# NaN guard on the edge attention scores: mask and predicated copy replaced by one compare-and-multiply

A Trainium2 kernel in raw Bass, reviewed for correctness before it was run.

## The reference

~~~python
import numpy as np
import jax
import jax.numpy as jnp
def _softmax(x, axis=-1):
    return jax.nn.softmax(x, axis=axis)
def _gelu(x):
    return jax.nn.gelu(x, approximate=True)
def _silu(x):
    return jax.nn.silu(x)
def _sigmoid(x):
    return jax.nn.sigmoid(x)
def _layernorm(x, axis=-1, eps=1e-05):
    m = jnp.mean(x, axis=axis, keepdims=True)
    v = jnp.var(x, axis=axis, keepdims=True)
    return (x - m) / jnp.sqrt(v + eps)
def _scatter_add(tgt, idx, src, axis=0):
    return tgt.at[idx].add(src)
def _segment_sum(src, seg, n):
    return jax.ops.segment_sum(src, seg, n)
kernel_name = 'mk_gnn_preln_d1_gnn_r32_bf7e59'
def setup_inputs(seed: int=0):
    np.random.seed(seed)
    _w = jnp.asarray
    def _rec_inputs():
        import jax
        import jax.numpy as jnp
        _gk = jax.random.key(seed)
        x = -0.000202 + 1 * jax.random.normal(jax.random.fold_in(_gk, 1), (3125, 128), jnp.float32)
        _s = jax.random.randint(jax.random.fold_in(_gk, 2), (50000,), 0, 3125, jnp.int32)
        _d = jax.random.randint(jax.random.fold_in(_gk, 3), (50000,), 0, 3125, jnp.int32)
        _loop = jnp.arange(3125, dtype=jnp.int32)
        src = jnp.concatenate([_s, _d, _loop])
        dst = jnp.concatenate([_d, _s, _loop])
        _o = jnp.argsort(dst, stable=True)
        src = src[_o]
        dst = dst[_o]
        return (x, src, dst)
    x, src, dst = _rec_inputs()
    def _L0_gnn_setup():
        import jax, jax.numpy as jnp
        import numpy as np
        N, E, D, H, L, FF = (50000, 15625, 128, 8, 2, 512)
        HD = D // H
        def _layernorm(x, g, b):
            mu = jnp.mean(x, axis=-1, keepdims=True)
            var = jnp.mean(jnp.square(x - mu), axis=-1, keepdims=True)
            return (x - mu) * jax.lax.rsqrt(var + 1e-05) * g + b
        def _forward(edge_index, x, Wq, bq, Wk, bk, Wv, bv, Wo, bo, Wpos, bpos, Wdeg, bdeg, ln1_g, ln1_b, ln2_g, ln2_b, W1, b1, W2, b2):
            n = x.shape[0]
            loops = jnp.arange(n, dtype=edge_index.dtype)
            src = jnp.concatenate([edge_index[0], loops])
            dst = jnp.concatenate([edge_index[1], loops])
            scale = np.float32(np.sqrt(HD))
            for l in range(L):
                xn = _layernorm(x, ln1_g[l], ln1_b[l])
                deg = jax.ops.segment_sum(jnp.ones_like(src, dtype=x.dtype), src, num_segments=n)
                deg = (deg - deg.mean()) / (jnp.std(deg, ddof=1) + 1e-06)
                pos = xn @ Wpos[l] + bpos[l] + deg[:, None] * Wdeg[l][0] + bdeg[l]
                xp = xn + pos
                q = (xp @ Wq[l] + bq[l]).reshape(n, H, HD)
                k = (xp @ Wk[l] + bk[l]).reshape(n, H, HD)
                v = (xp @ Wv[l] + bv[l]).reshape(n, H, HD)
                att = jnp.einsum('ehd,ehd->eh', q[dst], k[src]) / scale
                att = jnp.nan_to_num(jnp.clip(att, -50.0, 50.0), nan=0.0, posinf=50.0, neginf=-50.0)
                m = jax.ops.segment_max(att, dst, num_segments=n)
                ex = jnp.exp(att - m[dst])
                s = jax.ops.segment_sum(ex, dst, num_segments=n)
                alpha = ex / (s[dst] + 1e-16)
                msg = (v[src] * alpha[:, :, None]).reshape(-1, D)
                aggr = jax.ops.segment_sum(msg, dst, num_segments=n)
                x = x + (aggr @ Wo[l] + bo[l])
                h = jax.nn.gelu(_layernorm(x, ln2_g[l], ln2_b[l]) @ W1[l] + b1[l], approximate=False)
                x = x + (h @ W2[l] + b2[l])
            return x
        key = jax.random.key(seed)
        ks = jax.random.split(key, 16)
        inp = {'x': jax.random.normal(ks[0], (N, D), jnp.float32), 'edge_index': jax.random.randint(ks[1], (2, E), 0, N, jnp.int32)}
        def w(k, shape, fan_in):
            return jax.random.normal(k, shape, jnp.float32) / np.float32(np.sqrt(fan_in))
        inp['Wq'] = w(ks[2], (L, D, D), D)
        inp['Wk'] = w(ks[3], (L, D, D), D)
        inp['Wv'] = w(ks[4], (L, D, D), D)
        inp['Wo'] = w(ks[5], (L, D, D), D)
        inp['Wpos'] = w(ks[6], (L, D, D), D)
        inp['Wdeg'] = w(ks[7], (L, 1, D), 1)
        inp['W1'] = w(ks[8], (L, D, FF), D)
        inp['W2'] = w(ks[9], (L, FF, D), FF)
        for name, shape in [('bq', (L, D)), ('bk', (L, D)), ('bv', (L, D)), ('bo', (L, D)), ('bpos', (L, D)), ('bdeg', (L, D)), ('ln1_b', (L, D)), ('ln2_b', (L, D)), ('b1', (L, FF)), ('b2', (L, D))]:
            inp[name] = jnp.zeros(shape, jnp.float32)
        inp['ln1_g'] = jnp.ones((L, D), jnp.float32)
        inp['ln2_g'] = jnp.ones((L, D), jnp.float32)
        return inp
    _L0_gnn_all = _L0_gnn_setup()
    _L0_gnn_in = {k: v for k, v in _L0_gnn_all.items() if k in ('Wq', 'bq', 'Wk', 'bk', 'Wv', 'bv', 'Wo', 'bo', 'Wpos', 'bpos', 'Wdeg', 'bdeg', 'ln1_g', 'ln1_b', 'ln2_g', 'ln2_b', 'W1', 'b1', 'W2', 'b2')}
    del _L0_gnn_all
    return {'x': x, 'src': src, 'dst': dst, 'L0_gnn_Wq': _L0_gnn_in['Wq'], 'L0_gnn_bq': _L0_gnn_in['bq'], 'L0_gnn_Wk': _L0_gnn_in['Wk'], 'L0_gnn_bk': _L0_gnn_in['bk'], 'L0_gnn_Wv': _L0_gnn_in['Wv'], 'L0_gnn_bv': _L0_gnn_in['bv'], 'L0_gnn_Wo': _L0_gnn_in['Wo'], 'L0_gnn_bo': _L0_gnn_in['bo'], 'L0_gnn_Wpos': _L0_gnn_in['Wpos'], 'L0_gnn_bpos': _L0_gnn_in['bpos'], 'L0_gnn_Wdeg': _L0_gnn_in['Wdeg'], 'L0_gnn_bdeg': _L0_gnn_in['bdeg'], 'L0_gnn_ln1_g': _L0_gnn_in['ln1_g'], 'L0_gnn_ln1_b': _L0_gnn_in['ln1_b'], 'L0_gnn_ln2_g': _L0_gnn_in['ln2_g'], 'L0_gnn_ln2_b': _L0_gnn_in['ln2_b'], 'L0_gnn_W1': _L0_gnn_in['W1'], 'L0_gnn_b1': _L0_gnn_in['b1'], 'L0_gnn_W2': _L0_gnn_in['W2'], 'L0_gnn_b2': _L0_gnn_in['b2']}
def reference(x, src, dst, L0_gnn_Wq, L0_gnn_bq, L0_gnn_Wk, L0_gnn_bk, L0_gnn_Wv, L0_gnn_bv, L0_gnn_Wo, L0_gnn_bo, L0_gnn_Wpos, L0_gnn_bpos, L0_gnn_Wdeg, L0_gnn_bdeg, L0_gnn_ln1_g, L0_gnn_ln1_b, L0_gnn_ln2_g, L0_gnn_ln2_b, L0_gnn_W1, L0_gnn_b1, L0_gnn_W2, L0_gnn_b2):
    import jax
    import jax.numpy as jnp
    def _L0_gnn_ref(x, edge_index, Wq, bq, Wk, bk, Wv, bv, Wo, bo, Wpos, bpos, Wdeg, bdeg, ln1_g, ln1_b, ln2_g, ln2_b, W1, b1, W2, b2):
        import jax, jax.numpy as jnp
        import numpy as np
        N, E, D, H, L, FF = (50000, 15625, 128, 8, 2, 512)
        HD = D // H
        def _layernorm(x, g, b):
            mu = jnp.mean(x, axis=-1, keepdims=True)
            var = jnp.mean(jnp.square(x - mu), axis=-1, keepdims=True)
            return (x - mu) * jax.lax.rsqrt(var + 1e-05) * g + b
        def _forward(edge_index, x, Wq, bq, Wk, bk, Wv, bv, Wo, bo, Wpos, bpos, Wdeg, bdeg, ln1_g, ln1_b, ln2_g, ln2_b, W1, b1, W2, b2):
            n = x.shape[0]
            loops = jnp.arange(n, dtype=edge_index.dtype)
            src = jnp.concatenate([edge_index[0], loops])
            dst = jnp.concatenate([edge_index[1], loops])
            scale = np.float32(np.sqrt(HD))
            for l in range(L):
                xn = _layernorm(x, ln1_g[l], ln1_b[l])
                deg = jax.ops.segment_sum(jnp.ones_like(src, dtype=x.dtype), src, num_segments=n)
                deg = (deg - deg.mean()) / (jnp.std(deg, ddof=1) + 1e-06)
                pos = xn @ Wpos[l] + bpos[l] + deg[:, None] * Wdeg[l][0] + bdeg[l]
                xp = xn + pos
                q = (xp @ Wq[l] + bq[l]).reshape(n, H, HD)
                k = (xp @ Wk[l] + bk[l]).reshape(n, H, HD)
                v = (xp @ Wv[l] + bv[l]).reshape(n, H, HD)
                att = jnp.einsum('ehd,ehd->eh', q[dst], k[src]) / scale
                att = jnp.nan_to_num(jnp.clip(att, -50.0, 50.0), nan=0.0, posinf=50.0, neginf=-50.0)
                m = jax.ops.segment_max(att, dst, num_segments=n)
                ex = jnp.exp(att - m[dst])
                s = jax.ops.segment_sum(ex, dst, num_segments=n)
                alpha = ex / (s[dst] + 1e-16)
                msg = (v[src] * alpha[:, :, None]).reshape(-1, D)
                aggr = jax.ops.segment_sum(msg, dst, num_segments=n)
                x = x + (aggr @ Wo[l] + bo[l])
                h = jax.nn.gelu(_layernorm(x, ln2_g[l], ln2_b[l]) @ W1[l] + b1[l], approximate=False)
                x = x + (h @ W2[l] + b2[l])
            return x
        return _forward(edge_index, x, Wq, bq, Wk, bk, Wv, bv, Wo, bo, Wpos, bpos, Wdeg, bdeg, ln1_g, ln1_b, ln2_g, ln2_b, W1, b1, W2, b2)
    edge_index = jnp.stack([src, dst])
    h = jnp.maximum(_layernorm(x, axis=-1), 0.0)
    x = x + _L0_gnn_ref(h, edge_index, L0_gnn_Wq, L0_gnn_bq, L0_gnn_Wk, L0_gnn_bk, L0_gnn_Wv, L0_gnn_bv, L0_gnn_Wo, L0_gnn_bo, L0_gnn_Wpos, L0_gnn_bpos, L0_gnn_Wdeg, L0_gnn_bdeg, L0_gnn_ln1_g, L0_gnn_ln1_b, L0_gnn_ln2_g, L0_gnn_ln2_b, L0_gnn_W1, L0_gnn_b1, L0_gnn_W2, L0_gnn_b2)
    return x
_drawn_inputs = setup_inputs
def setup_inputs(seed=0):
    import zlib
    import numpy as np
    out = dict(_drawn_inputs(seed))
    spreads = {'L0_gnn_bq': (0.0, 0.1),
     'L0_gnn_bk': (0.0, 0.1),
     'L0_gnn_bv': (0.0, 0.1),
     'L0_gnn_bo': (0.0, 0.1),
     'L0_gnn_bpos': (0.0, 0.1),
     'L0_gnn_bdeg': (0.0, 0.1),
     'L0_gnn_ln1_g': (1.0, 0.2),
     'L0_gnn_ln1_b': (0.0, 0.1),
     'L0_gnn_ln2_g': (1.0, 0.2),
     'L0_gnn_ln2_b': (0.0, 0.1),
     'L0_gnn_b1': (0.0, 0.1),
     'L0_gnn_b2': (0.0, 0.1)}
    factors = {}
    for name, (base, spread) in spreads.items():
        noise = np.random.default_rng([zlib.crc32(name.encode()), seed]).standard_normal(out[name].shape)
        drawn = base * np.exp(spread * noise) if base else spread * noise
        out[name] = jnp.asarray(drawn.astype(out[name].dtype))
    for name, factor in factors.items():
        out[name] = (out[name] * factor).astype(out[name].dtype)
    return out
~~~

## The kernel before

This version passed the check below.

Parts that the change does not touch are left out, as marked.

~~~python
from contextlib import ExitStack
import numpy as np
import concourse.bass as bass
from concourse import mybir
F32 = mybir.dt.float32
BF16 = mybir.dt.bfloat16
I32 = mybir.dt.int32
U32 = mybir.dt.uint32
U8 = mybir.dt.uint8
ALU = mybir.AluOpType
ACT = mybir.ActivationFunctionType
AX = mybir.AxisListType.X
ENG = mybir.EngineType
P = 128
N, D, H, L, FF = 3125, 128, 8, 2, 512
HD = D // H
E = 103125
BLOCKS = -(-N // P)
NP = BLOCKS * P
TAIL = N - (BLOCKS - 1) * P
TILES = -(-E // P)
G = 4
RING = 8
OH = 8
OHT = 4
SEAMS = BLOCKS - 1
SEAM_GROUPS = SEAMS // G
MAIN_GROUPS = -(-(TILES - SEAMS) // G)
GROUPS = SEAM_GROUPS + MAIN_GROUPS
MAIN = MAIN_GROUPS * G
TILES_P = SEAMS + MAIN
HOTS = 2 * SEAM_GROUPS + MAIN_GROUPS
ROW_END, ROW_BEGIN, ROW_MAIN = 0, 32, 32 + SEAMS
SC = -(-(ROW_MAIN + MAIN) // P)
TC = -(-TILES_P // P)
BODY = 4
BODIES = HOTS // BODY
REL_BUFS = 3
FC = FF // P
COUNT_CONSTS = 2
HIST_CONSTS = 3
STEP_CONSTS = 12
CONSTS = 27
KV = 2 * D
AGG = D + H
LO = 64
HI = NP // LO
PAIR = 2
RANKED = BLOCKS - 1
CHUNK_SIZES = (3, 3, 3, 3, 3, 3, 3, 2, 2)
CHUNKS = [(sum(CHUNK_SIZES[:c]), size) for c, size in enumerate(CHUNK_SIZES)]
NCH = len(CHUNKS)
CB = max(CHUNK_SIZES)
def ready(c):
    last = CHUNKS[c][0] + CHUNKS[c][1]
    return GROUPS if last == BLOCKS else SEAM_GROUPS - (-(last * (MAIN - 2) // RANKED) // G)
READY = [ready(c) for c in range(NCH)]
BASE = [r + 1 for r in READY]
HT = 52
HSTEPS = -(-TILES // HT)
HP = HT // PAIR
HE = HSTEPS * HT
W_POS, W_QKV, W_O, W_1, W_2 = 0, D, 4 * D, 5 * D, 5 * D + FF
W_COLS = W_2 + FC * D
V_G1, V_B1, V_G2, V_B2, V_POS, V_DEG, V_FF = range(W_COLS, W_COLS + 7)
V_WDEG = V_FF + FC
V_ROWS = V_WDEG + 1
R_QKV, R_O, R_2, RC = 0, 3, 4, 5
W_ALL = V_ROWS + RC
PARTS = 3
X_LOADS, X_BLOCKS = 5, 5
NAT = [(b, min(4, BLOCKS - b)) for b in range(0, BLOCKS, 4)]
NATS = len(NAT)
KV_PAIRS = [(b, min(2, BLOCKS - b)) for b in range(0, BLOCKS, 2)]
KV_EARLY = 4
KV_ORDER = [k for i in range(KV_EARLY) for k in (i, KV_EARLY + i)] + list(range(2 * KV_EARLY, len(KV_PAIRS)))
HALVES = [(0, 12), (12, BLOCKS)]
ROW_GROUPS = [24 + 17 * i for i in range(11)]
ROWS_A_SLOT = 8
ROW_SLOTS = -(-P // ROWS_A_SLOT)
ROW_TILE = G - 1
ROW_PARTS = 4
DVE_NORM, DVE_O, DVE_LN2, DVE_Y, DVE_LN1, DVE_QKV, DVE_SCORES, DVE_LOOP = 0, 2, 4, 9, 11, 13, 15, 17
PE_OUT, PE_O, PE_LN2, PE_FF, PE_Y, PE_LN1, PE_QKV = 1, 2, 5, 6, 8, 12, 13
ACT_OUT, ACT_STD2, ACT_LN2, ACT_FF, ACT_STD1, ACT_LN1, ACT_Q, ACT_LOOP = 1, 3, 5, 6, 10, 12, 15, 16
SP_OUT, SP_TABLE = 10, 15
SP_LOOP1, DVE_LOOP1_SCORES, ACT_LOOP1, DVE_LOOP1 = -6, 0, 0, 2
def loop1_slot(c):
    return 24 + 7 * c
SLOTS = BASE[-1] + DVE_LOOP + 1
LATE = NCH - 2
LATE_DVE = {DVE_LN2: -5, DVE_Y: 1, DVE_LN1: 5, DVE_QKV: 12, DVE_SCORES: 13, DVE_LOOP: 15}
LATE_PE = {PE_LN2: -4, PE_FF: -3, PE_FF + 1: -2, PE_Y: -1, PE_LN1: 5, PE_QKV: 9}
LATE_ACT = {ACT_STD2: -6, ACT_LN2: -4, ACT_FF: -3, ACT_FF + 1: -2, ACT_STD1: 2, ACT_LN1: 5, ACT_Q: 13, ACT_LOOP: 14}
LATE_SP = {SP_OUT: 6, SP_TABLE: 13}
DVE_NEXT, ACT_NEXT = 6, (12, 16)
# ... lines 97 to 107 left out
PICK_GROUPS = [36 + 27 * i for i in range(7)]
PICKS = 2
PICK_AHEAD = BLOCKS + 3
# ... lines 111 to 170 left out
    for c in range(NATS):
        use(0, c, "q", (1, 4, 5, 6, 7, 3)[c % 6])
    for l in range(1, L):
        use(0, l, "u", 4)
        use(0, l, "fold", 5)
    for phase in range(1, L + 1):
        for s in range(SLOTS):
            for c in range(NCH):
                a, b = (4, 6) if c == NCH - 1 else (3, 1) if c == NCH - 2 else (1, 3)
                at = s - BASE[c]
                if at == PE_OUT:
                    use(phase, c, "out", a)
                elif at == PE_O:
                    use(phase, c, "o", b)
                elif at == PE_LN2:
                    use(phase, c, "ln2", a)
                elif at in (PE_FF, PE_FF + 1):
                    use(phase, c, f"f{2 * (at - PE_FF)}", 5 if c == NCH - 1 and at > PE_FF else b)
                    use(phase, c, f"f{2 * (at - PE_FF) + 1}", 7 if c == NCH - 1 and at > PE_FF else a)
                elif at == PE_Y:
                    use(phase, c, "y", b)
                if phase < L:
                    if at == PE_LN1:
                        use(phase, c, "ln1", a)
                    elif at == PE_QKV and c == NCH - 1:
                        use(phase, c, "p0", 5)
                        use(phase, c, "p1", 7)
                        use(phase, c, "pq", b)
                    elif at == PE_QKV:
                        use(phase, c, "p0", a)
                        use(phase, c, "p1", b)
                    elif at == PE_QKV + 1 and CHUNKS[c][1] == 3:
                        use(phase, c, "p2", a)
    return turns
TURN = turn_numbers()
def build(nc, x_in, src_flat, src_tiles, dst_tiles, dst_last, weights, out):
    with ExitStack() as ctx:
        def sb(name, shape, dt=F32):
            return ctx.enter_context(nc.sbuf_tensor(name, shape, dt))
        def sem(name):
            return ctx.enter_context(nc.semaphore(name))
        bank = [ctx.enter_context(nc.psum_tensor(f"bank{i}", [P, 512], F32)) for i in range(8)]
        kv_table = [nc.dram_tensor(f"kv_table{l}", [NP, KV], F32, kind="Internal").ap() for l in range(L)]
        pick_table = nc.dram_tensor("pick_table", [len(PICK_GROUPS), PICKS * P], F32, kind="Internal").ap()
        rel_table = nc.dram_tensor("rel_table", [SC * P, P], BF16, kind="Internal").ap()
        iota_free = sb("iota_free", [P, P])
        ones = sb("ones", [P, P])
        ones3 = sb("ones3", [PARTS, P], BF16)
        ident = sb("ident", [P, P])
        eps = sb("eps", [P, 1])
        minus_p = sb("minus_p", [P, 1])
        plus_p = sb("plus_p", [P, 1])
        zeros = sb("zeros", [P, G * H])
        valid = sb("valid", [P, BLOCKS])
        w = [sb(f"w{l}", [P, W_ALL]) for l in range(L)]
        bias_col = sb("bias_col", [P, L, RC])
        bias_bf = sb("bias_bf", [P, PARTS, L, RC], BF16)
        bias_f = sb("bias_f", [P, PARTS * L * RC])
        bias_parts = sb("bias_parts", [PARTS * L * RC, D], BF16)
        bias3 = sb("bias3", [PARTS, L * RC, D], BF16)
        u_deg = sb("u_deg", [P, L, 3 * D])
        kv_bias = sb("kv_bias", [P, KV])
        pos_bias = sb("pos_bias", [P, L])
        x = sb("x", [P, BLOCKS, D])
        xn = sb("xn", [P, 2, CB, D])
        xnT = sb("xnT", [P, 2, CB * P])
        qkv = sb("qkv", [P, 2, CB, 3 * D])
        hT = sb("hT", [P, FC, CB * P])
        q = sb("q", [P, BLOCKS, D])
        agg = sb("agg", [P, BLOCKS, AGG])
        loops = sb("loops", [P, BLOCKS, AGG])
        loop_kv = sb("loop_kv", [P, 2, CB, KV])
        x_nat = sb("x_nat", [P, BLOCKS, D])
        stats = sb("stats", [P, BLOCKS, 6])
        mv = sb("mv", [P, BLOCKS, 2])
        std = sb("std", [P, BLOCKS])
        rstd = sb("rstd", [P, BLOCKS])
        shift = sb("shift", [P, BLOCKS])
        x_sums = sb("x_sums", [P, 2, BLOCKS])
        loop_att = sb("loop_att", [P, BLOCKS * H])
        loop_nan = sb("loop_nan", [P, BLOCKS * H], U8)
        rsum = sb("rsum", [P, BLOCKS, H])
        rel = sb("rel", [P, SC * P])
        srcidx = sb("srcidx", [P, SC * P], U32)
        rankrow = sb("rankrow", [1, SC * P], I32)
        relT = sb("relT", [P, REL_BUFS, BODY, G * P], BF16)
        apart = sb("apart", [P, G * P], BF16)
        kvr = sb("kvr", [P, RING, G, KV])
        kv_rows = sb("kv_rows", [P, 2, KV])
        pick_src = sb("pick_src", [P, PICKS * P])
        pick_kv = sb("pick_kv", [P, 2, KV])
        pick_apart = sb("pick_apart", [P, PICKS * P], BF16)
        pick_hot = sb("pick_hot", [P, 2, PICKS * P])
        minus_node = sb("minus_node", [P, BLOCKS])
        row_src = sb("row_src", [ROW_PARTS, -(-len(ROW_GROUPS) // ROW_PARTS), P], I32)
        onehot = sb("onehot", [P, OH, G, P])
        onehotT = sb("onehotT", [P, OHT, G, P])
        prod = sb("prod", [P, G, D])
        att = sb("att", [P, 2, G * H])
        attc = sb("attc", [P, 2, G * H])
        attnan = sb("attnan", [P, 2, G * H], U8)
        msg = sb("msg", [P, 2, G, AGG])
        last_i = sb("last_i", [P, TC], I32)
        last_f = sb("last_f", [P, TC])
        thr = sb("thr", [P, BLOCKS - 1])
        count = sb("count", [P, BLOCKS - 1])
        first = sb("first", [P, BLOCKS + 1])
        number = sb("number", [P, BLOCKS])
        pinned = sb("pinned", [P, BLOCKS])
        size = sb("size", [P, BLOCKS])
        key = sb("key", [P, BLOCKS])
        keydiag = sb("keydiag", [BLOCKS, BLOCKS])
        keycol = sb("keycol", [BLOCKS, 1])
        sizecol = sb("sizecol", [BLOCKS, 1])
        larger = sb("larger", [BLOCKS, 2, BLOCKS])
        after = sb("after", [BLOCKS, 1])
        backward = sb("backward", [BLOCKS, BLOCKS])
        placed = sb("placed", [BLOCKS, BLOCKS])
        begin = sb("begin", [P, BLOCKS])
        end = sb("end", [P, BLOCKS])
        ahead = sb("ahead", [P, BLOCKS])
        seam_of = sb("seam_of", [P, 2, BLOCKS])
        seam_tile = sb("seam_tile", [P, 2, BLOCKS])
        main_no = sb("main_no", [P, SC])
        permrow = sb("permrow", [1, BLOCKS], I32)
        stepno = sb("stepno", [P, SC])
        steprank = sb("steprank", [P, SC])
        stepblock = sb("stepblock", [P, SC])
        block128 = sb("block128", [P, SC])
        tile_f = sb("tile_f", [P, SC])
        tileno = sb("tileno", [P, SC], U32)
        rankT = sb("rankT", [SC, P], I32)
        blockrank = sb("blockrank", [1, BLOCKS], I32)
        deg = sb("deg", [P, 2, BLOCKS])
        degsq = sb("degsq", [P, BLOCKS])
        degsum = sb("degsum", [P, 1])
        degstd = sb("degstd", [P, 1])
        spare = onehot[:].rearrange("p o g c -> p (o g c)")
        below = spare[:, 0:(BLOCKS - 1) * TC].rearrange("p (b c) -> p b c", c=TC)
        ended, inside = (spare[:, P + k * SC * BLOCKS:P + (k + 1) * SC * BLOCKS].rearrange("p (c b) -> p c b", b=BLOCKS) for k in (1, 2))
        blockno = spare[0:BLOCKS, 6 * P:7 * P]
        src_nat = qkv[:].rearrange("p u b c -> p (u b c)")[:, 0:HE].bitcast(I32)
        spare = agg[:].rearrange("p b c -> p (b c)")
        low_i = spare[:, 0:HE].bitcast(I32)
        high_i = spare[:, HE:2 * HE].bitcast(I32)
        xn_nat = spare[:, 0:NP].rearrange("p (b c) -> p b c", c=D)
        spare = loops[:].rearrange("p b c -> p (b c)")
        xnT_nat = spare[:, 0:NP]
        x_raw = spare[:, 0:NP].rearrange("p (b c) -> p b c", c=D)
        x0 = x_nat
        spare = q[:].rearrange("p b c -> p (b c)")
        low, high = (spare[:, k * HE // 2:(k + 1) * HE // 2].bitcast(BF16) for k in range(2))
        spare = spare[:, HE:HE + 2 * SC * P]
        step_dst, step_src = (spare[:, k * SC * P:(k + 1) * SC * P].bitcast(I32) for k in range(2))
# ... lines 325 to 337 left out
        counts = spare[:, 4 * D:4 * D + HI]
        halves = spare[:, 5 * D:5 * D + 3 * LO]
        degT = xn[0:BLOCKS, 0, 0, :]
        kv_nat = [(0, 16, onehot[:].rearrange("p o g c -> p (o g c)")), (16, 24, kv_rest), (24, BLOCKS, xn[:, 1, :, :].rearrange("p b c -> p (b c)"))]
# ... lines 342 to 444 left out
        s_clip = sem("s_clip")
        s_attc = sem("s_attc")
        s_ex = sem("s_ex")
        s_den = sem("s_den")
# ... lines 449 to 610 left out
                k = l * len(ROW_GROUPS) + i
                if part == 0:
                    if i == 0:
                        table_done(l)
                    if k >= 2:
                        sp.wait_ge(s_msg, (k - 2) // len(ROW_GROUPS) * GROUPS + ROW_GROUPS[(k - 2) % len(ROW_GROUPS)] + 1)
                p0, p1 = part * ROWS_A_SLOT, min(P, (part + 1) * ROWS_A_SLOT)
                nodes = nc.values_load_multi_w_load_instructions(row_src[i % ROW_PARTS:i % ROW_PARTS + 1, i // ROW_PARTS, p0:p1], engines=(ENG.SP,), min_val=0, max_val=NP - 1,
                                                                 skip_runtime_bounds_check_because="the number of a node")[1]
                for p, node in zip(range(p0, p1), nodes):
                    sp.dma_start(kv_rows[p:p + 1, k % 2, :], kv_table[l][bass.ds(node, 1), :]).then_inc(s_kv_rows[k % 2], 16)
            for l in range(L):
                for s in range(SLOTS):
                    for body in range(REL_BUFS, L * BODIES):
                        if s < GROUPS and group_of((body - REL_BUFS + 1) * BODY - 1) - 1 == l * GROUPS + s:
                            rel_rows(body)
                    for i, g in enumerate(ROW_GROUPS):
                        part = s - (g - 3 - ROW_SLOTS)
                        if 0 <= part < ROW_SLOTS:
                            fetch_rows(l, i, part)
                    for c, at in parts_at(s, LATE_SP):
                        if l == 0 and s - loop1_slot(c) == SP_LOOP1:
                            load_loops(c)
                        if l + 1 < L and at == SP_TABLE:
                            store_table(l + 1, c)
                        if l + 1 == L and at == SP_OUT:
                            store_out(c)
                if l == 0:
                    load_x0()
            sp.wait_ge(s_out, 16 * BLOCKS)
        @program.gpsimd
        def _(pool):
            def iota(t, pattern, base, per_partition=0):
                pool.iota(t, pattern, base=base, channel_multiplier=per_partition, allow_small_or_imprecise_dtypes=True).then_inc(s_const, 1)
            iota(thr[:], [[P, BLOCKS - 1]], P)
            pool.memset(ones[:], 1.0).then_inc(s_const, 1)
            iota(digit, [[1, LO], [0, 2]], 0)
            iota(pinned[:, 0:RANKED], [[1, RANKED]], 0)
            pool.memset(pinned[:, RANKED:BLOCKS], 1e6).then_inc(s_const, 1)
            pool.memset(first[:, 0:1], -1.0).then_inc(s_const, 1)
            pool.memset(first[:, BLOCKS:BLOCKS + 1], float(TILES_P)).then_inc(s_const, 1)
            pool.memset(ident[:], 0.0).then_inc(s_const, 1)
            iota(plus_p[:], [[0, 1]], 0, 1)
            iota(backward[:], [[-1, BLOCKS]], BLOCKS - 1)
            iota(blockno, [[0, P]], 0, 1)
            pool.wait_ge(s_const, STEP_CONSTS - 1)
            pool.affine_select(out=ident[:], in_=ident[:], compare_op=ALU.not_equal, fill=1.0, base=0, pattern=[[-1, P]], channel_multiplier=1).then_inc(s_const, 1)
            iota(stepno[:], [[P, SC]], 0, 1)
            iota(main_no[:], [[P, SC]], 0, 1)
            iota(number[:], [[1, BLOCKS]], 0)
            iota(iota_free[:], [[1, P]], 0)
            iota(minus_p[:], [[0, 1]], 0, -1)
            iota(minus_node[:], [[-P, BLOCKS]], 0, -1)
            for t, value in ((valid[:], 1.0), (ones3[:], 1.0), (eps[:], 1e-5), (zeros[:], 0.0), (halves, 0.0)):
                pool.memset(t, value).then_inc(s_const, 1)
            pool.wait_ge(s_const, CONSTS - 4)
            pool.affine_select(out=main_no[:, 0:1], in_=main_no[:, 0:1], compare_op=ALU.is_ge, fill=0.0, base=-ROW_MAIN, pattern=[[0, 1]], channel_multiplier=1).then_inc(s_const, 1)
            pool.affine_select(out=valid[:], in_=valid[:], compare_op=ALU.is_ge, fill=0.0, base=N - 1, pattern=[[-P, BLOCKS]], channel_multiplier=-1).then_inc(s_const, 1)
            for k, rows_of in enumerate((slice(0, LO), slice(LO, 2 * LO))):
                pool.wait_ge(s_const, CONSTS - 2 + k)
                pool.tensor_copy(halves[rows_of, LO:2 * LO], ident[rows_of, rows_of]).then_inc(s_const, 1)
            pool.wait_ge(s_const, CONSTS)
            def fetch_rows(rows_of, tiles):
                for c in range(SC):
                    pool.indirect_dma_start(rows_of[:, c * P:(c + 1) * P], None, tiles, bass.IndirectOffsetOnAxis(ap=tileno[:, c:c + 1], axis=0)).then_inc(s_rows, 16)
            def split_bias():
                pool.wait_ge(*read(0, 0, "bias"))
                for k in range(PARTS):
                    pool.tensor_copy(bias_bf[:, k, :, :], bias_col[:]).then_inc(s_split, 1)
                    pool.wait_ge(s_split, 2 * k + 1)
                    if k < PARTS - 1:
                        pool.tensor_tensor(bias_col[:], bias_col[:], bias_bf[:, k, :, :], ALU.subtract).then_inc(s_split, 1)
                        pool.wait_ge(s_split, 2 * k + 2)
                pool.tensor_copy(bias_f[:], bias_bf[:].rearrange("p k l c -> p (k l c)")).then_inc(s_split, 1)
            for l in range(L):
                pool.wait_ge(s_w[l], 16)
                pool.tensor_copy(wdeg_wide[:, l, :], w[l][:, V_WDEG:V_WDEG + 1].broadcast_to([P, D])).then_inc(s_wdeg, 1)
            pool.wait_ge(s_tileno, 1)
            fetch_rows(step_dst, dst_tiles)
            fetch_rows(step_src, src_tiles)
            split_bias()
            pool.wait_ge(s_rows, 16 * 2 * SC)
            pool.tensor_copy(step_dst_f, step_dst).then_inc(s_rows_f, 1)
            pool.tensor_copy(step_src_f, step_src).then_inc(s_rows_f, 1)
            pool.wait_ge(s_rows_f, 1)
            pool.wait_ge(s_block128, 1)
            by_step = step_dst_f.rearrange("p (c e) -> p c e", e=P)
            pool.tensor_tensor(by_step, by_step, block128[:].unsqueeze(2).broadcast_to([P, SC, P]), ALU.subtract).then_inc(s_rows_f, 1)
            pool.wait_ge(s_rows_f, 3)
            pool.tensor_copy(rel_bf, step_dst_f).then_inc(s_rel_bf, 1)
            for c in range(NATS):
                pool.wait_ge(*full(0, c, "T"))
            pool.memset(agg[:], 0.0).then_inc(s_zero, 1)
            for k in (2, 3):
                pool.wait_ge(*read(0, k, "rows"))
            for n in range(L * GROUPS):
                l, g = step_of(n)
                if n == 0:
                    pool.wait_ge(s_first_table, 16 * len(KV_PAIRS))
                elif g == 0:
                    for u in range(2):
                        c = NCH - 1 - u
                        pool.wait_ge(s_table[buffer(l, c)], stored(l, c))
                if n >= RING:
                    pool.wait_ge(s_msg, n - RING + 1)
                for j in range(pool_gathers(n)):
                    step = row_of(n, at_begin=True) + j
                    pool.indirect_dma_start(kvr[:, n % RING, j, :], None, kv_table[l], bass.IndirectOffsetOnAxis(ap=srcidx[:, step:step + 1], axis=0)).then_inc(s_kv[n % RING], 16)
        @program.tensor
        def _(pe):
# ... lines 721 to 726 left out
            def bias_row(o, l, r, rows=1, begins=False):
                return pe.matmul(o, ones3[:], bias3[:, l * RC + r:l * RC + r + rows, :].rearrange("k c e -> k (c e)"), start=begins, stop=not begins)
            pe.wait_ge(s_const, COUNT_CONSTS)
            pe.wait_ge(s_count, 1)
# ... lines 731 to 739 left out
            def fold_bias():
                pe.wait_ge(s_const, CONSTS)
                claim(0, 0, "posT")
                for l in range(L):
# ... lines 744 to 795 left out
            def spread_bias():
                pe.wait_ge(s_bias3, 16 * PARTS)
                claim(0, 0, "wide")
                pe.matmul(use(0, 0, "wide")[:, 0:KV], ones3[:], bias3[:, R_QKV + 1:R_QKV + 3, :].rearrange("k c e -> k (c e)"), start=True, stop=True).then_inc(full(0, 0, "wide")[0], 1)
            def queries(c):
                b0, nb = NAT[c]
# ... lines 802 to 843 left out
            for h in range(2):
                mm = pe.matmul(deg_ps, halves[:, (1 - h) * LO:(3 - h) * LO], counts[:, h::2], start=h == 0, stop=h == 1)
            mm.then_inc(s_deg_ps, 1)
            keys_values(3)
# ... lines 848 to 998 left out
        def _(act):
            def root_var(s_var, var, source, target, s_done):
                act.wait_ge(s_var, var)
                act.activation(target, source, ACT.Sqrt, bias=eps[:]).then_inc(s_done, 1)
            act.wait_ge(s_digits_i, 1)
            act.copy(low, low_i).then_inc(s_digits, 1)
            act.wait_ge(s_digits_i, 2)
            act.copy(high, high_i).then_inc(s_digits, 1)
            act.wait_ge(s_const, CONSTS)
            for b in range(BLOCKS):
                if b % X_BLOCKS == 0:
# ... lines 1010 to 1033 left out
            def untranspose_nat(c):
                cols = slice(NAT[c][0] * P, (NAT[c][0] + NAT[c][1]) * P)
                act.wait_ge(*full(0, c, "T"))
                act.activation(xnT_nat[:, cols], bank[TURN[0, c, "T"][0]][:, 0:cols.stop - cols.start], ACT.Identity,
                               bias=w[0][:, V_B1:V_B1 + 1], scale=w[0][:, V_G1:V_G1 + 1]).then_inc(read(0, c, "T")[0], 1)
            def keep_rows(k):
                act.wait_ge(*full(0, k, "rows"))
                cols = slice(k % 2 * 4 * P, min(SC, (k % 2 + 1) * 4) * P)
                act.copy((rel, srcidx)[k // 2][:, cols], bank[TURN[0, k, "rows"][0]][:, 0:cols.stop - cols.start]).then_inc(read(0, k, "rows")[0], 1)
            def keep_degree(l):
                act.wait_ge(*full(0, l, "u"))
# ... lines 1045 to 1105 left out
            def dense_parts(phase, s):
                for c, at in parts_at(s, LATE_ACT):
# ... lines 1108 to 1112 left out
                    elif at == ACT_STD2:
                        root_var(s_var2, (phase - 1) * BLOCKS + by, mv[:, b0:by, 1], std[:, b0:by], s_std2)
                        if c == NCH - 1:
                            act.activation(degsq[:, 0:1], eps[:], ACT.Gelu)
                    elif at == ACT_LN2:
                        untranspose(phase, c, "ln2")
# ... lines 1119 to 1173 left out
            def edge_exp(n):
                act.wait_ge(s_attc, n + 1)
                t = gathers(n)
                act.activation(ex[:, 0:t * H], attc[:, n % 2, 0:t * H], ACT.Exp).then_inc(s_ex, 1)
                if n >= 2:
                    act.wait_ge(s_agg_ps, n - 1)
                act.activation(msg[:, n % 2, 0:t, D:AGG], attc[:, n % 2, 0:t * H].rearrange("p (j h) -> p j h", h=H), ACT.Exp).then_inc(s_den, 1)
            act.wait_ge(s_pick_table, 16 * PICKS * len(PICK_GROUPS))
            edge_spread(0)
# ... lines 1183 to 1201 left out
        def _(dve):
# ... lines 1203 to 1250 left out
            def place_steps():
# ... lines 1252 to 1254 left out
                dve.tensor_copy(blockrank[:], bank[0][0:1, BLOCKS:2 * BLOCKS]).then_inc(s_blockrank, 1)
                link(dve.tensor_scalar(begin[:], bank[0][:, 2 * BLOCKS:3 * BLOCKS], float(ROW_MAIN), None, ALU.add))
                link(dve.tensor_tensor(end[:], begin[:], size[:], ALU.add))
                link(dve.scalar_tensor_tensor(out=ahead[:], in0=first[:, 0:BLOCKS], scalar=1.0, in1=begin[:], op0=ALU.add, op1=ALU.subtract))
                dve.wait_ge(s_const, CONSTS)
                dve.tensor_scalar(seam_of[:, 0, :], number[:], plus_p[:], float(-ROW_END), ALU.subtract, ALU.is_equal)
                link(dve.tensor_scalar(seam_of[:, 1, :], number[:], plus_p[:], float(1 - ROW_BEGIN), ALU.subtract, ALU.is_equal))
                dve.tensor_tensor(seam_tile[:, 0, :], seam_of[:, 0, :], first[:, 1:BLOCKS + 1], ALU.mult)
                link(dve.tensor_tensor(seam_tile[:, 1, :], seam_of[:, 1, :], first[:, 0:BLOCKS], ALU.mult))
# ... lines 1264 to 1275 left out
                link(dve.tensor_tensor(tile_f[:], tile_f[:], main_no[:], ALU.add))
                dve.tensor_scalar(tileno[:], tile_f[:], float(TILES_P - 1), None, ALU.min).then_inc(s_tileno, 1)
                link(dve.tensor_tensor(inside, inside, by_block(number[:], SC), ALU.mult))
                dve.tensor_reduce(stepblock[:], inside, AX, ALU.add).then_inc(s_stepblock, 1)
                dve.wait_ge(s_stepblock, 1)
                dve.tensor_scalar(block128[:], stepblock[:], float(P), None, ALU.mult).then_inc(s_block128, 1)
            def scale_queries():
                for l in range(L):
# ... lines 1284 to 1354 left out
            dve.wait_ge(s_deg_ps, 1)
            dve.scalar_tensor_tensor(out=deg[:, 0, :], in0=deg_ps, scalar=1.0 - (E + N) / N, in1=valid[:], op0=ALU.add, op1=ALU.mult).then_inc(s_deg_in, 1)
            keep_early(2)
            dve.wait_ge(s_degstd, 1)
# ... lines 1359 to 1432 left out
            def self_scores(queries, keys, b0, nb, s_done):
                cols = slice(b0 * H, (b0 + nb) * H)
                link(dve.tensor_tensor(prod[:, 0:nb, :], queries, keys, ALU.mult))
                link(dve.tensor_reduce(loop_att[:, cols], prod[:, 0:nb, :].rearrange("p b (h d) -> p (b h) d", d=HD), AX, ALU.add))
                link(dve.tensor_tensor(loop_nan[:, cols], loop_att[:, cols], loop_att[:, cols], ALU.not_equal))
                link(dve.tensor_scalar(loop_att[:, cols], loop_att[:, cols], -50.0, 50.0, ALU.max, ALU.min))
                dve.copy_predicated(loop_att[:, cols], loop_nan[:, cols], zeros[:, 0:nb * H]).then_inc(s_done, 1)
            def loop_scores(phase, c):
                b0, nb = CHUNKS[c]
# ... lines 1442 to 1468 left out
                            loop1_values(c)
                    if at == DVE_NORM:
                        attention_norm(phase, c)
                    elif at == DVE_O:
                        add_to_x(phase, c, "o")
                        norm_stats(c, s_var2)
                    elif at == DVE_LN2:
                        normalise(phase, c, s_std2, s_rstd2, s_xn2)
                        if phase == L:
                            add_x0(c)
                    elif at == DVE_Y:
                        add_to_x(phase, c, "y")
                        if phase < L:
                            norm_stats(c, s_var1)
                    if phase < L:
                        if at == DVE_LN1:
                            normalise(phase, c, s_std1, s_rstd1, s_xn1)
                        elif at == DVE_QKV and c == NCH - 1:
                            qkv_out_last(phase, c)
                        elif at == DVE_QKV:
                            qkv_out(phase, c, 0)
                            qkv_out(phase, c, 1)
                        elif at == DVE_QKV + 1 and nb == 3:
                            qkv_out(phase, c, 2)
                        elif at == DVE_SCORES:
                            loop_scores(phase, c)
                        elif at == DVE_LOOP:
                            loop_values(phase, c)
            def edge_onehot(n):
                for h, m in enumerate(hots(n)):
                    row = row_of(n, at_begin=h == 1)
                    if m >= OH:
                        dve.wait_ge(s_agg_ps, group_of(m - OH) + 1)
                    dve.tensor_tensor(onehot[:, m % OH, :, :], iota_ps.unsqueeze(1).broadcast_to([P, G, P]),
                                      rel[:, row:row + G].unsqueeze(2).broadcast_to([P, G, P]), ALU.is_equal).then_inc(s_oh, 1)
            def edge_prod(n):
                dve.wait_ge(s_kv[n % RING], landed(n))
                dve.wait_ge(s_qe, n + 1)
                t = gathers(n) - by_rows(n)
                if by_pick(n):
                    dve.wait_ge(s_pick_kept, pick_turn(n) + 1)
                if by_rows(n):
                    k = row_turn(n)
                    dve.wait_ge(s_kv_rows[k % 2], 16 * P * (k // 2 + 1))
                    dve.tensor_tensor(prod[:, t, :], kv_rows[:, k % 2, 0:D], bank[2][:, t * D:(t + 1) * D], ALU.mult)
                dve.tensor_tensor(prod[:, 0:t, :], kvr[:, n % RING, 0:t, 0:D], bank[2][:, 0:t * D].rearrange("p (j c) -> p j c", c=D), ALU.mult).then_inc(s_prod, 1)
            def edge_att(n):
                dve.wait_ge(s_prod, n + 1)
                t = gathers(n)
                dve.tensor_reduce(att[:, n % 2, 0:t * H], prod[:, 0:t, :].rearrange("p j (h d) -> p (j h) d", d=HD), AX, ALU.add).then_inc(s_att, 1)
            def edge_clip(n):
                dve.wait_ge(s_att, n + 1)
                cols = slice(0, gathers(n) * H)
                dve.tensor_tensor(attnan[:, n % 2, cols], att[:, n % 2, cols], att[:, n % 2, cols], ALU.not_equal)
                dve.tensor_scalar(attc[:, n % 2, cols], att[:, n % 2, cols], -50.0, 50.0, ALU.max, ALU.min).then_inc(s_clip, 1)
            def edge_guard(n):
                dve.wait_ge(s_clip, n + 1)
                cols = slice(0, gathers(n) * H)
                dve.copy_predicated(attc[:, n % 2, cols], attnan[:, n % 2, cols], zeros[:, cols]).then_inc(s_attc, 1)
            def edge_msg(n):
                dve.wait_ge(s_ex, n + 1)
                t = gathers(n) - by_rows(n)
                if by_rows(n):
                    dve.tensor_tensor(by_head(msg[:, n % 2, t:t + 1, 0:D]), by_head(kv_rows[:, row_turn(n) % 2:row_turn(n) % 2 + 1, D:KV]),
                                      ex[:, t * H:(t + 1) * H].rearrange("p (j h) -> p j h", h=H).unsqueeze(3).broadcast_to([P, 1, H, HD]), ALU.mult)
                dve.tensor_tensor(by_head(msg[:, n % 2, 0:t, 0:D]), by_head(kvr[:, n % RING, 0:t, D:KV]),
                                  ex[:, 0:t * H].rearrange("p (j h) -> p j h", h=H).unsqueeze(3).broadcast_to([P, t, H, HD]), ALU.mult).then_inc(s_msg, 1)
            def edge_add(n, j, ranks):
                if j == 0:
                    dve.wait_ge(s_agg_ps, n + 1)
                dve.wait_ge(s_agg, sums_by(n) + j)
                if not is_seam(n) and sums(n) == G:
                    j = (j - 1) % G
                target = agg[:, bass.ds(ranks[j], 1), :].rearrange("p a c -> p (a c)")
                dve.tensor_tensor(target, target, sum_ps(n, j), ALU.add).then_inc(s_agg, 1)
            def edge_iteration(n):
                g = n % GROUPS
                ranks = read_ranks(ENG.DVE, n - 2) if g >= 2 else None
                def add(j):
                    if g >= 2:
                        edge_add(n - 2, j, ranks)
                edge_prod(n)
                add(0)
                if g >= 1:
                    edge_msg(n - 1)
                add(1)
                edge_att(n)
                add(2)
                edge_clip(n)
                add(3)
                if g >= 2 and is_seam(n - 2):
                    add(G)
                if g + 2 < GROUPS:
                    edge_onehot(n + 2)
                edge_guard(n)
            dve.tensor_copy(iota_ps, iota_free[:]).then_inc(s_iota_ps, 1)
            def queries_nat(c):
                b0, nb = NAT[c]
                k = TURN[0, c, "q"][0]
                dve.wait_ge(*full(0, c, "q"))
                if c >= 2:
                    dve.wait_ge(s_q_ranked[c % 2], moved(c - 2))
                for j in range(nb):
                    ins = dve.scalar_tensor_tensor(out=q_nat[:, c % 2, j, :], in0=u_deg[:, 0, 0:D], scalar=deg[:, 0, b0 + j:b0 + j + 1], in1=bank[k][:, j * D:(j + 1) * D], op0=ALU.mult, op1=ALU.add)
                ins.then_inc(s_read[k], 1)
                dve.wait_ge(*read(0, c, "q"))
            for c in range(NATS):
                queries_nat(c)
                if c == 1:
                    dve.wait_ge(s_degT_ps, 1)
                    dve.tensor_copy(degT, degT_ps).then_inc(s_degT, 1)
                elif c == 3:
# ... lines 1581 to 1615 left out
OUT_SHAPE = (N, D)
def kernel(**inputs):
    import concourse.bacc as bacc
    from concourse.bass_utils import run_bass_kernel_spmd
    def get(name):
        return np.asarray(inputs["L0_gnn_" + name])
    x_pad = np.concatenate([np.asarray(inputs["x"]), np.zeros((NP - N, D), np.float32)])
    pad = TILES_P * P - E
    src_tiles = np.concatenate([np.asarray(inputs["src"]), np.full(pad, NP - 1, np.int32)]).reshape(TILES_P, P)
# ... lines 1625 to 1639 left out
    args = {k: nc.dram_tensor(k, a.shape, mybir.dt.from_np(a.dtype), kind="ExternalInput").ap() for k, a in arrays.items()}
    out = nc.dram_tensor("out", OUT_SHAPE, F32, kind="ExternalOutput").ap()
# ... lines 1642 to 1645 left out
~~~

## The change

The edge loop on VectorE clips the attention scores to [-50, 50] and must turn a NaN score into 0, as the reference's `nan_to_num` does. The old form built a byte mask with `not_equal` and applied it with `copy_predicated`. The new form makes one `scalar_tensor_tensor` of the guard: it compares the raw score with a column of minus infinity and multiplies the clipped score by the 0-or-1 result. This removes one VectorE instruction per group and the `attnan` buffer, at the price of one more constant set up by GpSimd.

~~~diff
--- before.py
+++ after.py
@@ -39,9 +39,9 @@
 FC = FF // P
 COUNT_CONSTS = 2
 HIST_CONSTS = 3
 STEP_CONSTS = 12
-CONSTS = 27
+CONSTS = 28
 KV = 2 * D
 AGG = D + H
 LO = 64
 HI = NP // LO
@@ -220,8 +220,9 @@
         eps = sb("eps", [P, 1])
         minus_p = sb("minus_p", [P, 1])
         plus_p = sb("plus_p", [P, 1])
         zeros = sb("zeros", [P, G * H])
+        lowest = sb("lowest", [P, 1])
         valid = sb("valid", [P, BLOCKS])
         w = [sb(f"w{l}", [P, W_ALL]) for l in range(L)]
         bias_col = sb("bias_col", [P, L, RC])
         bias_bf = sb("bias_bf", [P, PARTS, L, RC], BF16)
@@ -267,9 +268,8 @@
         onehotT = sb("onehotT", [P, OHT, G, P])
         prod = sb("prod", [P, G, D])
         att = sb("att", [P, 2, G * H])
         attc = sb("attc", [P, 2, G * H])
-        attnan = sb("attnan", [P, 2, G * H], U8)
         msg = sb("msg", [P, 2, G, AGG])
         last_i = sb("last_i", [P, TC], I32)
         last_f = sb("last_f", [P, TC])
         thr = sb("thr", [P, BLOCKS - 1])
@@ -660,9 +660,9 @@
             iota(number[:], [[1, BLOCKS]], 0)
             iota(iota_free[:], [[1, P]], 0)
             iota(minus_p[:], [[0, 1]], 0, -1)
             iota(minus_node[:], [[-P, BLOCKS]], 0, -1)
-            for t, value in ((valid[:], 1.0), (ones3[:], 1.0), (eps[:], 1e-5), (zeros[:], 0.0), (halves, 0.0)):
+            for t, value in ((valid[:], 1.0), (ones3[:], 1.0), (eps[:], 1e-5), (zeros[:], 0.0), (lowest[:], float("-inf")), (halves, 0.0)):
                 pool.memset(t, value).then_inc(s_const, 1)
             pool.wait_ge(s_const, CONSTS - 4)
             pool.affine_select(out=main_no[:, 0:1], in_=main_no[:, 0:1], compare_op=ALU.is_ge, fill=0.0, base=-ROW_MAIN, pattern=[[0, 1]], channel_multiplier=1).then_inc(s_const, 1)
             pool.affine_select(out=valid[:], in_=valid[:], compare_op=ALU.is_ge, fill=0.0, base=N - 1, pattern=[[-P, BLOCKS]], channel_multiplier=-1).then_inc(s_const, 1)
@@ -1518,14 +1518,13 @@
                 dve.tensor_reduce(att[:, n % 2, 0:t * H], prod[:, 0:t, :].rearrange("p j (h d) -> p (j h) d", d=HD), AX, ALU.add).then_inc(s_att, 1)
             def edge_clip(n):
                 dve.wait_ge(s_att, n + 1)
                 cols = slice(0, gathers(n) * H)
-                dve.tensor_tensor(attnan[:, n % 2, cols], att[:, n % 2, cols], att[:, n % 2, cols], ALU.not_equal)
                 dve.tensor_scalar(attc[:, n % 2, cols], att[:, n % 2, cols], -50.0, 50.0, ALU.max, ALU.min).then_inc(s_clip, 1)
             def edge_guard(n):
                 dve.wait_ge(s_clip, n + 1)
                 cols = slice(0, gathers(n) * H)
-                dve.copy_predicated(attc[:, n % 2, cols], attnan[:, n % 2, cols], zeros[:, cols]).then_inc(s_attc, 1)
+                dve.scalar_tensor_tensor(out=attc[:, n % 2, cols], in0=att[:, n % 2, cols], scalar=lowest[:], in1=attc[:, n % 2, cols], op0=ALU.is_ge, op1=ALU.mult).then_inc(s_attc, 1)
             def edge_msg(n):
                 dve.wait_ge(s_ex, n + 1)
                 t = gathers(n) - by_rows(n)
                 if by_rows(n):
~~~

## The check

The check is the build for the chip, then a run in the instruction-level simulator with its race detector on. The run must end, and the outputs must be finite and agree with the reference within bounds. The ways it can end:

A. it passes
B. a data race: two accesses to the same memory (SBUF, PSUM or DRAM) that nothing orders, a PSUM bank conflict among them
C. a semaphore race: a wait that different increments can meet, or an increment or clear that is not ordered with a wait and can change what the wait sees
D. deadlock or hang: instructions wait on each other for ever, whether the build finds the cycle, the simulator stops, or the run times out
E. NaN or inf turns up in an output or on the way
F. wrong values: finite, but they differ from the reference by more than the check allows
G. a read of memory that was never written or still holds another tile's data, or an access out of bounds
H. the build refuses the kernel: no space, an operand or instruction that the hardware rules do not allow, or a check of the builder such as low-precision accumulation
I. the chip stops the program with an error

## The review, before the run

**Constant count.** `s_const` is incremented only by Pool.
- The eleven operations from `thr` to `blockno` give 11, which meets `STEP_CONSTS - 1`. The `ident` select makes 12.
- Six iotas (`stepno` to `minus_node`) make 18. The memset loop now has six entries, making 24.
- The next wait is `CONSTS - 4` = 24, so every memset has landed before the selects.
- The two selects make 26, which is `CONSTS - 2`. The first copy into `halves` makes 27 for the second wait, and the second copy makes 28 = `CONSTS`.
- The new entry and the raised constant agree. The earlier thresholds sit before the insertion and do not move.

**Visibility of `lowest`.** Pool writes it once. VectorE runs `dve.wait_ge(s_const, CONSTS)` in `place_steps`, long before the edge loop, and nothing rewrites the column. The stale-scalar hazard of an immediately preceding producer does not arise.

**`att` now lives longer.** `edge_guard(n)` reads `att[:, n % 2]`, which formerly was last read in `edge_clip(n)`.
- Read after write: `edge_clip` waits `s_att >= n + 1` on the same queue before the guard.
- Reuse: the next writer of that half is `edge_att(n + 2)`. The guard increments `s_attc`; ACT waits `s_attc >= n + 1`, then increments `s_ex`; `edge_msg(n)` in iteration n + 1 waits `s_ex >= n + 1`. Iteration n + 2 writes only after that.
- `edge_att(n + 1)` uses the other half.
- At a layer boundary, `GROUPS` reuses the half of `GROUPS - 2`, whose message was made in iteration `GROUPS - 1`. `GROUPS + 1` reuses the half of `GROUPS - 1`. Its message must be made before the next layer, because the last sums need it, but that call is in lines not shown.

**`attc`.** The guard reads and writes the same elements in place, one for one, after `dve.wait_ge(s_clip, n + 1)`. `s_clip` and `s_attc` still rise by one per group. Reuse by `edge_clip(n + 2)` is unchanged: `edge_add` waits on `s_agg_ps`, which follows both exponentials.

**Shapes and operands.** `in0`, `in1` and the output are all `[P, gathers(n) * H]` fp32 in SBUF from partition 0. The scalar is `[P, 1]` fp32, also from partition 0, so there is no quadrant mismatch and no PSUM operand. The columns read are those that `edge_att` wrote for the same n. SBUF use falls.

**Leftovers.** No visible line mentions `attnan` any more. `zeros` is still needed by `self_scores`, which keeps its own `loop_nan`.

**Numerics.** For every finite score, `att >= -inf` is 1, and 1 times the clipped score is exact. An infinite score also keeps its clipped value. For a NaN score the compare gives 0, but the result is zero only if the max/min clip already turned NaN into a number, since 0 times NaN is NaN. The old predicated copy did not depend on that. The layer-normalised, finite inputs here do not produce NaN scores, so the check does not exercise this.

**Least trusted place.** `(lowest[:], float("-inf"))` deliberately places a non-finite constant in a memset. A builder that cannot encode an infinite immediate would refuse it. A simulator that rejects non-finite instruction results would stop at the memset or at its first reader. No line shown rules either out. By value the infinity is harmless: it enters only a comparison, whose result is 0 or 1, and never reaches the multiply or the exponential.

Dependencies and counts close; the infinite constant is the main remaining risk.

A 0.60, B 0.05, C 0.02, D 0.02, E 0.17, F 0.03, G 0.01, H 0.09, I 0.01

Forecast: A

## The result

The version produced NaN or inf.

~~~text
NonfiniteError: lowest has 128 nonfinite elements, 100%
~~~

## The repair

A later version passed the same check. Against the failing version:

~~~diff
--- before.py
+++ after.py
@@ -34,19 +34,19 @@
 SC = -(-(ROW_MAIN + MAIN) // P)
 TC = -(-TILES_P // P)
 BODY = 4
 BODIES = HOTS // BODY
 REL_BUFS = 3
 FC = FF // P
 COUNT_CONSTS = 2
 HIST_CONSTS = 3
 STEP_CONSTS = 12
-CONSTS = 28
+CONSTS = 27
 KV = 2 * D
 AGG = D + H
 LO = 64
 HI = NP // LO
 PAIR = 2
 RANKED = BLOCKS - 1
 CHUNK_SIZES = (3, 3, 3, 3, 3, 3, 3, 2, 2)
 CHUNKS = [(sum(CHUNK_SIZES[:c]), size) for c, size in enumerate(CHUNK_SIZES)]
 NCH = len(CHUNKS)
@@ -215,19 +215,18 @@
         rel_table = nc.dram_tensor("rel_table", [SC * P, P], BF16, kind="Internal").ap()
         iota_free = sb("iota_free", [P, P])
         ones = sb("ones", [P, P])
         ones3 = sb("ones3", [PARTS, P], BF16)
         ident = sb("ident", [P, P])
         eps = sb("eps", [P, 1])
         minus_p = sb("minus_p", [P, 1])
         plus_p = sb("plus_p", [P, 1])
         zeros = sb("zeros", [P, G * H])
-        lowest = sb("lowest", [P, 1])
         valid = sb("valid", [P, BLOCKS])
         w = [sb(f"w{l}", [P, W_ALL]) for l in range(L)]
         bias_col = sb("bias_col", [P, L, RC])
         bias_bf = sb("bias_bf", [P, PARTS, L, RC], BF16)
         bias_f = sb("bias_f", [P, PARTS * L * RC])
         bias_parts = sb("bias_parts", [PARTS * L * RC, D], BF16)
         bias3 = sb("bias3", [PARTS, L * RC, D], BF16)
         u_deg = sb("u_deg", [P, L, 3 * D])
         kv_bias = sb("kv_bias", [P, KV])
@@ -655,19 +654,19 @@
             iota(blockno, [[0, P]], 0, 1)
             pool.wait_ge(s_const, STEP_CONSTS - 1)
             pool.affine_select(out=ident[:], in_=ident[:], compare_op=ALU.not_equal, fill=1.0, base=0, pattern=[[-1, P]], channel_multiplier=1).then_inc(s_const, 1)
             iota(stepno[:], [[P, SC]], 0, 1)
             iota(main_no[:], [[P, SC]], 0, 1)
             iota(number[:], [[1, BLOCKS]], 0)
             iota(iota_free[:], [[1, P]], 0)
             iota(minus_p[:], [[0, 1]], 0, -1)
             iota(minus_node[:], [[-P, BLOCKS]], 0, -1)
-            for t, value in ((valid[:], 1.0), (ones3[:], 1.0), (eps[:], 1e-5), (zeros[:], 0.0), (lowest[:], float("-inf")), (halves, 0.0)):
+            for t, value in ((valid[:], 1.0), (ones3[:], 1.0), (eps[:], 1e-5), (zeros[:], 0.0), (halves, 0.0)):
                 pool.memset(t, value).then_inc(s_const, 1)
             pool.wait_ge(s_const, CONSTS - 4)
             pool.affine_select(out=main_no[:, 0:1], in_=main_no[:, 0:1], compare_op=ALU.is_ge, fill=0.0, base=-ROW_MAIN, pattern=[[0, 1]], channel_multiplier=1).then_inc(s_const, 1)
             pool.affine_select(out=valid[:], in_=valid[:], compare_op=ALU.is_ge, fill=0.0, base=N - 1, pattern=[[-P, BLOCKS]], channel_multiplier=-1).then_inc(s_const, 1)
             for k, rows_of in enumerate((slice(0, LO), slice(LO, 2 * LO))):
                 pool.wait_ge(s_const, CONSTS - 2 + k)
                 pool.tensor_copy(halves[rows_of, LO:2 * LO], ident[rows_of, rows_of]).then_inc(s_const, 1)
             pool.wait_ge(s_const, CONSTS)
             def fetch_rows(rows_of, tiles):
@@ -1517,19 +1516,19 @@
                 t = gathers(n)
                 dve.tensor_reduce(att[:, n % 2, 0:t * H], prod[:, 0:t, :].rearrange("p j (h d) -> p (j h) d", d=HD), AX, ALU.add).then_inc(s_att, 1)
             def edge_clip(n):
                 dve.wait_ge(s_att, n + 1)
                 cols = slice(0, gathers(n) * H)
                 dve.tensor_scalar(attc[:, n % 2, cols], att[:, n % 2, cols], -50.0, 50.0, ALU.max, ALU.min).then_inc(s_clip, 1)
             def edge_guard(n):
                 dve.wait_ge(s_clip, n + 1)
                 cols = slice(0, gathers(n) * H)
-                dve.scalar_tensor_tensor(out=attc[:, n % 2, cols], in0=att[:, n % 2, cols], scalar=lowest[:], in1=attc[:, n % 2, cols], op0=ALU.is_ge, op1=ALU.mult).then_inc(s_attc, 1)
+                dve.scalar_tensor_tensor(out=attc[:, n % 2, cols], in0=att[:, n % 2, cols], scalar=float("-inf"), in1=attc[:, n % 2, cols], op0=ALU.is_ge, op1=ALU.mult).then_inc(s_attc, 1)
             def edge_msg(n):
                 dve.wait_ge(s_ex, n + 1)
                 t = gathers(n) - by_rows(n)
                 if by_rows(n):
                     dve.tensor_tensor(by_head(msg[:, n % 2, t:t + 1, 0:D]), by_head(kv_rows[:, row_turn(n) % 2:row_turn(n) % 2 + 1, D:KV]),
                                       ex[:, t * H:(t + 1) * H].rearrange("p (j h) -> p j h", h=H).unsqueeze(3).broadcast_to([P, 1, H, HD]), ALU.mult)
                 dve.tensor_tensor(by_head(msg[:, n % 2, 0:t, 0:D]), by_head(kvr[:, n % RING, 0:t, D:KV]),
                                   ex[:, 0:t * H].rearrange("p (j h) -> p j h", h=H).unsqueeze(3).broadcast_to([P, t, H, HD]), ALU.mult).then_inc(s_msg, 1)
             def edge_add(n, j, ranks):
~~~

## Which parts matter

Each of these was run through the same check:

- only the part of the repair at lines 43 to 43 (from `CONSTS = 28`) of the failing version: failed with a data race ("RaceCondition: Serialization hazard (Pool instruction with Q7 core 0 reading SBUF partitions 64-79 then Pool instruction with Q7 core 4 reading SBUF partitions 64-79): the earlier instruction is Pool instruction #33 and engine Pool is only synchronized with Pool instructions through #32 when the current instruction issues; two Q7 cores both reading, or both writing, the same 16 SBUF partitions at the same time can corrupt data and hang the Pool engine (seen on trn2 hardware). Make the Pool engine wait for the earlier instruction's completion before it is")
- only the part of the repair at lines 664 to 664 (from `for t, value in ((valid[:], 1.0), (ones3[:], 1.0), (eps[:], 1e-5), (ze`) of the failing version: deadlocked ("DeadlockException: Deadlock detected! / simulate(): machine quiescent with 54 timeline(s) still parked — deadlock: /   core 0 I-21743: parked on SemWait { wait: SyncWait { sync_type: semaphore, id: 109, ant_name: Some("s_const"), wait_mode: sem_ge_imm, wait_value: Some(24), wait_reg: None }, receive_overhead_ns: 35 }")
- only the part of the repair at lines 1526 to 1526 (from `dve.scalar_tensor_tensor(out=attc[:, n % 2, cols], in0=att[:, n % 2, c`) of the failing version: passed the check

## Why

The fault is that minus infinity is kept in an SBUF buffer that a VectorE instruction takes as an operand. Two lines form it:

- GpSimd fills the column through the memset entry `(lowest[:], float("-inf"))`.
- `edge_guard` reads it with `scalar=lowest[:]`.

The diff contains every mention of `lowest`, so the guard is its only reader. The buffer is `sb("lowest", [P, 1])`, which is 128 elements, all minus infinity. That is the message exactly: `lowest has 128 nonfinite elements, 100%`.

**Where the check fires.** It fires on the read, not on the memset. The run with only the guard line repaired still has the memset of minus infinity, the buffer and `CONSTS = 28`, and it passed. An infinity that sits in SBUF unread did not stop the run. The operand check at the guard did.

**Nothing else was wrong by value.** `att >= -inf` gives 1 for any finite score, and 1 times the clipped score is that score. The infinity enters only the comparison. No non-finite result is needed to explain the message, which names the input column rather than `attc`.

**What the repair does.** The deciding line replaces `scalar=lowest[:]` with `scalar=float("-inf")`. The comparison and the multiply are the same, but the infinity now travels as an instruction immediate and no tensor operand holds it. The passing run shows that the build and the simulator accept that immediate. For the arithmetic this silences the check rather than correcting a number, since the guard computes what it computed before.

**The other lines are clean-up.** Removing the memset and returning `CONSTS` to 27 take out a constant that no longer has a reader. They must go together, as the two runs of single parts show.

- *Only `CONSTS = 27`.* The six memsets stay, so Pool makes 11 + 1 + 6 + 6 + 2 + 2 = 28 increments. The closing `pool.wait_ge(s_const, CONSTS)` asks for 27, which the first copy into `halves` already supplies. The second copy, on partitions 64 to 127, may still be running when the next Pool instruction issues. The race message fits: Q7 core 0 reads partitions 64-79 in the earlier instruction and core 4 reads them in the later one.
- *Only the memset removed.* `CONSTS` is still 28, so `pool.wait_ge(s_const, CONSTS - 4)` asks for 24. Before that line Pool has made 11 + 1 + 6 + 5 = 23 increments. The next increments are the two selects, which come after the wait in the same Pool stream. Pool is parked on 24 and cannot reach them, as the deadlock text says.

Deleting the `lowest` allocation together with the memset and the count is tidy but does not decide the result. It was not run as a part by itself.

**Not settled.** The guard turns a NaN score into 0 only if the max/min clip has already made it a number, because 0 times NaN is NaN. That holds for the failing and the repaired version alike, and no run above tests it. A large finite negative value in `lowest` might also satisfy the operand check, but it would send a score of minus infinity to 0 instead of -50; not run.

## On a chip

Nothing shown suggests that the infinity does harm on a chip: it feeds only an `is_ge` whose result is 0 or 1, so by the code's arithmetic it reaches no stored value. Whether the max/min clip turns a NaN score into a number there, as the guard needs, is not shown. The Trainium skill's page "DVE: scalar operands, raw-bit mode, write accounting and state across instructions" says fp32 pointer scalars were probed bit-exact, but does not say how an infinite one is treated, and no chip run is shown.

## The review in hindsight

The review found the place and came close to the mechanism. It named `(lowest[:], float("-inf"))` as least trusted and wrote that a simulator rejecting non-finite instruction results "would stop at the memset or at its first reader", adding "No line shown rules either out". It still chose A at 0.60 and gave E 0.17.

What it set against that risk was "By value the infinity is harmless", which is true. That answers whether the numbers come out right, not whether a non-finite operand is tolerated on the way, which was the open question. Its own phrase, "non-finite instruction results", also pointed at outputs, while the message concerns an operand.

Two lines side by side showed the exposure before any run: a buffer filled entirely with minus infinity, and an instruction that takes that buffer as its scalar. The check as printed also counts NaN or inf "on the way" as an ending, so an infinity placed on purpose in a buffer that an instruction reads deserved more than 0.17.

The count was right: 24, 26, 27 and 28 meet their waits, and the two single-part runs confirm that the entry and the constant belong together. Its remark about 0 times NaN is also correct, and remains untested.

## What to carry to other kernels

When a change puts an infinity into a buffer as a sentinel, look for the instruction that reads the buffer: here the simulator rejected the read even though the value only fed a comparison, while the same infinity as an immediate passed. "Harmless by value" does not close a question about a finiteness check. When a constant is added to or taken from a counted set-up sequence, recount every wait derived from the total: one increment too many left the last copy uncovered, and one too few parked the engine on its own later increments.
